# A change to a kernel

A Trainium2 kernel in raw Bass. Each change is traced through the code before it is run; then its result is given, and at the end why.

## The inputs

The reference program's inputs, by name, type and shape:

~~~text
L0_attn_a_x: float32 [8, 256, 512]
L0_attn_a_w_qkv: float32 [512, 768]
L0_attn_a_w_o: float32 [512, 512]
L0_attn_b_wq: float32 [512, 512]
L0_attn_b_wk: float32 [512, 128]
L0_attn_b_wv: float32 [512, 128]
L0_attn_b_wo: float32 [512, 512]
L0_ffn_gate_w: float32 [8, 512]
L0_ffn_base_w: float32 [512, 512]
L0_ffn_base_b: float32 [512]
L0_ffn_lora_A: float32 [8, 16, 512]
L0_ffn_lora_B: float32 [8, 512, 16]
~~~

## The kernel

This version passes the check below. Parts that the changes do not touch are left out, as marked.

~~~python
from contextlib import ExitStack
import concourse.bass as bass
from concourse import mybir
F32 = mybir.dt.float32
F32R = mybir.dt.float32r
U32 = mybir.dt.uint32
ALU = mybir.AluOpType
ACT = mybir.ActivationFunctionType
AX = mybir.AxisListType
P = 128
D = 512
NT = 16
NB = 8
NL = 2
SLOTS = NL * NB
LAST = 2 * SLOTS - 1
RING = 15
XR = 5
EPS = 1e-5
LOWEST = -3e38
SEMS = """axn oxn fxn at ft ah fh al fl nba nbf nga ngf nea nef npa npf nca ncf q0 q1 q2 qe0 qe1 qe2 sw0 sw1 sw2 rc0 rc1 rc2 rs0 rs1
rs2 ra0 ra1 ra2 rh0 rh1 rh2 rl0 rl1 rl2 vt ve st0 st1 st2 st3 sa m mz ml mt mc md0 md1 b ex sel pq pv oe0 oe1 xc
lc rp rd rr mu oh ol om ox fA fe fg fb fC fx xb mx mi mif gx gn w0 w1 te tw wf lw wt wh ll whi wlv wlp vz vinit half out0
out1 out2 out3 xl0 xl1 x0_0 x0_1 x1 x2 x3 x4 c_id c_trig c_km c_kr kr c_mask c_bias c_iota wd0 wd1 wd2 wd3 wd4 wd5 wd6 wd7 wl0 wl1 wl2 wl3 wl4 wl5 wl6 wl7 wl8
wl9 wl10 wl11 wl12 wl13 wl14 wl15 wl16"""
class Waits:
    def __init__(self, e):
        self.e, self.passed = e, {}
    def wait_ge(self, sem, value):
        if value > self.passed.get(id(sem), 0):
            self.passed[id(sem)] = value
            self.e.wait_ge(sem, value)
def hybrid_block_kernel(nc, x_in, wqa, woa, wqb, wob, wg, wb, wl, bias_in, trig_in, kmask_in, krow_in, iden_in,
                        mask_in, iota_in, sums, mid, out):
    with ExitStack() as ctx:
        def sb(name, shape, dt):
            return ctx.enter_context(nc.sbuf_tensor(name, shape, dt))
        def pb(name, shape):
            return ctx.enter_context(nc.psum_tensor(name, shape, F32))
        X = sb("X", [P, 2 * XR, D], F32)
# ... lines 41 to 45 left out
        WG = sb("WG", [P, 4, 272], F32R)
# ... lines 47 to 51 left out
        XH = sb("XH", [P, 4, D], F32R)
        XL = sb("XL", [P, 4, D], F32R)
        Qf = sb("Qf", [P, 6, 256], F32)
        Qs = sb("Qs", [P, 5, 256], F32)
        R = sb("R", [P, 9, 256], F32R)
        Rh = sb("Rh", [P, 4, 256], F32R)
        QK = sb("QK", [P, 4, 1536], F32R)
        V = sb("V", [P, 2, 2, 8, 32], F32)
        PT = sb("PT", [P, RING, 512], F32)
        EF = sb("EF", [P, 2, 2, 2, 128], F32)
        ND = sb("ND", [P, 2, 2, 2, 128], F32)
        Lc = sb("Lc", [P, 128], F32)
        OH = sb("OH", [P, 4, 2, 128], F32R)
        OL = sb("OL", [P, 4, 2, 128], F32R)
# ... lines 66 to 83 left out
        LH = sb("LH", [P, 256], F32R)
        LL = sb("LL", [P, 256], F32R)
# ... lines 86 to 92 left out
        def queries(p, k):
            return QK[0:k, p % 4, 0:1024].rearrange("r (j q t) -> r j q t", j=4, q=2)
        def keys(p, k):
            return QK[0:k, p % 4, 1024:1536].rearrange("r (a q t) -> r a q t", a=2, q=2)
        SA = [pb(f"SA{i}", [P, 512]) for i in range(2)]
        SB = [pb(f"SB{i}", [P, 512]) for i in range(2)]
        T = [pb(f"T{i}", [P, 512]) for i in range(4)]
        S = {name: ctx.enter_context(nc.semaphore("s_" + name)) for name in SEMS.split()}
        def cols(dram, c, n):
            return dram[c * P:(c + 1) * P, 0:n]
        wch = [(cols(wqa, c, 768), WQh[:, c, :], WQl[:, c, :], 768) for c in range(4)]
        wch += [(cols(woa, c, D), WOh[:, c, :], WOl[:, c, :], D) for c in range(4)]
        wch += [(cols(wg, c, 136), WG[:, c, 0:136], WG[:, c, 136:272], 136) for c in range(4)]
        wch += [(cols(wb, c, D), WBh[:, c, :], WBl[:, c, :], D) for c in range(4)]
        wch += [(cols(wl, 0, D), WLh[:, :], WLl[:, :], D)]
        wch += [(cols(wqb, c, 768), WQh[:, c, :], WQl[:, c, :], 768) for c in range(4)]
        wch += [(cols(wob, c, D), WOh[:, c, :], WOl[:, c, :], D) for c in range(4)]
# ... lines 110 to 116 left out
        def split_low(e, w, k):
            w.wait_ge(S["whi"], k + 1)
            e.tensor_tensor(wch[k][2], wland[k], wch[k][1].bitcast(F32), ALU.subtract).then_inc(
                S["wlv" if k < 4 else "wlp"], 1)
        def weight(w, k):
            if k < 4:
                w.wait_ge(S["wlv"], k + 1)
            else:
                w.wait_ge(S["wlp"], k - 3)
# ... lines 126 to 131 left out
        def xi(c, n):
            return n % 2 + 2 * int(c == "f")
        def xt(n):
            return 2 * (n // 2 % XR) + n % 2
# ... lines 136 to 169 left out
        def normalise(e, w, h):
            w.wait_ge(S["rr"], 32 * (h + 1))
            w.wait_ge(S["xc"], 16 * (h + 1))
            n = ND[:, 0, :, :, :].rearrange("p q j t -> p (q j t)")
            d = ND[:, 1, :, :, :].rearrange("p q j t -> p (q j t)")
            e.tensor_tensor(n, n, d, ALU.mult).then_inc(S["mu"], 1)
        def out_low(e, w, h):
# ... lines 177 to 181 left out
            e.tensor_tensor(OL[:, c, :, :].rearrange("p j q t -> p q j t"), ND[:, 0, :, :, :],
                            OH[:, c, :, :].rearrange("p j q t -> p q j t").bitcast(F32),
                            ALU.subtract).then_inc(S["ol"], 1)
        block = ctx.enter_context(nc.Block())
        @block.sync
        def _(e):
# ... lines 188 to 191 left out
            def sw(s, b):
                w.wait_ge(S[f"qe{b}"], s + 1)
                w.wait_ge(S[f"ra{b}"], s)
                e.dma_start(Qs[0:P:2, chunks(b), :], Qf[1:P:2, chunks(b), :]).then_inc(S[f"sw{b}"], 16)
                e.dma_start(Qs[1:P:2, chunks(b), :], Qf[0:P:2, chunks(b), :]).then_inc(S[f"sw{b}"], 16)
            def st(p, i):
                s, gg = divmod(p, 4)
                for b in ((0, 1), (2,), (0, 1, 2))[i]:
                    w.wait_ge(S[f"rl{b}" if i else f"rh{b}"], s + 1)
                w.wait_ge(S["b"], 6 * p - 18)
                rows, done = slice(32 * gg, 32 * gg + 32), S[f"st{gg}"]
                if i == 0:
                    e.dma_start(QK[0:64, gg, 0:1024].bitcast(F32), Rh[rows, :, :].rearrange("r c t -> r (c t)").unsqueeze(
                        1).to_broadcast([32, 2, 1024]).bitcast(F32)).then_inc(done, 16)
                elif i == 1:
                    e.dma_start(QK[0:64, gg, 1024:1536].bitcast(F32),
                                R[rows, 4:8, :].rearrange("r c t -> r (c t)").bitcast(F32)).then_inc(done, 16)
                else:
                    e.dma_start(QK[64:96, gg, :].bitcast(F32),
                                R[rows, 0:6, :].rearrange("r c t -> r (c t)").bitcast(F32)).then_inc(done, 16)
            def xc(h):
                w.wait_ge(S["oe0"], h + 1)
                w.wait_ge(S["oe1"], h + 1)
                w.wait_ge(S["rd"], 16 * h)
                e.dma_start(Lc[:, :], EF[1:P:8, :, :, :, :].rearrange("p o q j t -> p (o q j t)")).then_inc(S["lc"], 16)
                e.dma_start(ND[1:P:2, 0, :, :, :], EF[0:P:2, 1, :, :, :]).then_inc(S["xc"], 16)
            def xq(h):
                w.wait_ge(S["oe0"], h + 1)
                w.wait_ge(S["oe1"], h + 1)
                e.dma_start(ND[1:P:2, 0, :, :, :], EF[0:P:2, 1, :, :, :]).then_inc(S["xc"], 16)
                e.dma_start(ND[0:P:2, 1, :, :, :], EF[1:P:2, 0, :, :, :]).then_inc(S["lc"], 16)
            def rd(h):
                w.wait_ge(S["rp"], h + 1)
                w.wait_ge(S["rr"], 32 * h)
                e.dma_start(sums.rearrange("a (b c) -> (a b) c", c=128), Lc[:, :]).then_inc(S["rd"], 16)
            def rr(h):
                w.wait_ge(S["rd"], 16 * (h + 1))
                w.wait_ge(S["mu"], h)
                for o in range(2):
                    e.dma_start(ND[o:P:2, 1, :, :, :].rearrange("p q j t -> p (q j t)"), sums.rearrange(
                        "r (o x) -> o r x", o=2)[o].unsqueeze(1).to_broadcast([16, 4, 512])).then_inc(S["rr"], 16)
            def store(n):
                w.wait_ge(S["fx"], n + 1)
                w.wait_ge(S[f"out{n % 4}"], 16 * (n // 4))
                t = n % NT
                e.dma_start((out if n >= NT else mid)[t * P:(t + 1) * P, :], X[:, xt(n), :]).then_inc(S[f"out{n % 4}"], 16)
            def xl(s):
                for n in (2 * s - 2 * XR, 2 * s - 2 * XR + 1) + ((2 * s - NT, 2 * s - NT + 1) if s >= NB else ()):
# ... lines 240 to 244 left out
            for i in range(2):
                e.dma_start(X[:, i, :], x_in[P * i:P * i + P, :]).then_inc(S[f"x0_{i}"], 16)
            e.dma_start(iden[:, :], iden_in).then_inc(S["c_id"], 16)
            for k in range(4):
                e.dma_start(wland[k], wch[k][0]).then_inc(S[f"wl{k}"], 16)
            e.dma_start(trig[:, :, :].rearrange("p a t -> p (a t)"), trig_in).then_inc(S["c_trig"], 16)
            e.dma_start(kmask[:, :], kmask_in).then_inc(S["c_km"], 16)
            e.dma_start(mask[:, :], mask_in).then_inc(S["c_mask"], 16)
            e.dma_start(ND[96:100, 0, :, :, :].rearrange("r q j t -> r (q j t)"), krow_in).then_inc(S["c_kr"], 16)
            e.dma_start(X[:, 2:4, :], x_in[256:512, :].rearrange("(t p) d -> p t d", p=P)).then_inc(S["x1"], 16)
            for k in range(4, 17):
                e.dma_start(wland[k], wch[k][0]).then_inc(S[f"wl{k}"], 16)
# ... lines 257 to 298 left out
            xl(15); st(52, 0); st(53, 0); st(52, 2); st(53, 2); xc(24); st(54, 0); st(54, 2); st(54, 1); rd(24)
            sw(14, 2); rr(24); st(55, 0); st(55, 1); st(55, 2); sw(14, 0); xc(25); rd(25); sw(14, 1); rr(25)
            st(56, 1); store(22); store(23); st(57, 1); st(56, 0); st(57, 0); st(56, 2); st(57, 2); xc(26)
            st(58, 0); st(58, 2); st(58, 1); rd(26); sw(15, 2); rr(26); st(59, 0); st(59, 1); st(59, 2)
            sw(15, 0); xc(27); rd(27); rr(27); sw(15, 1); st(60, 1); store(24); store(25); st(61, 1); st(60, 0)
            st(61, 0); st(60, 2); st(61, 2); xc(28); st(62, 0); st(62, 2); st(62, 1); rd(28); rr(28); st(63, 0)
            st(63, 1); st(63, 2); xc(29); rd(29); store(26); rr(29); store(27); xc(30); rd(30); rr(30); xq(31)
            store(28); store(29); store(30); store(31)
            for i in range(4):
                w.wait_ge(S[f"out{i}"], 16 * (2 * NT // 4))
        @block.tensor
        def _(e):
            w = Waits(e)
            def front(c, n, t, free):
                w.wait_ge(S[c + "xn"], n + 1)
                w.wait_ge(S["c_id"], 16)
                if free[0]:
                    w.wait_ge(S[free[0]], free[1] + 1)
                for k in range(4):
                    ins = e.transpose(t[:, k * P:(k + 1) * P], xn[:, int(c == "f"), k * P:(k + 1) * P], iden[:, :])
                ins.then_inc(S[c + "t"], 1)
            def warm(n, c=256, t=SB[1]):
                w.wait_ge(S["vinit"], 1)
                for i in range(n):
                    e.matmul(t[:, 0:c], V[:, 0, 0, 0:4, :].rearrange("p g d -> p (g d)"),
                             V[:, :, :, :, :].rearrange("p s o g d -> p (s o g d)")[:, 0:c], start=True, stop=True,
                             skip_group_check=True)
            def qkv(s, b, k, t, free=("", 0)):
                weight(w, k if s < NB else 17 + k)
                w.wait_ge(S["al"], 2 * s + 2)
                if free[0]:
# ... lines 330 to 346 left out
            def A(p, i):
                s, gg = divmod(p, 4)
                k = 6 * p + i
                w.wait_ge(S[f"st{gg}"], 48 * (s + 1))
                w.wait_ge(S["m"], k - 1)
                t = SA[k % 2]
                if i >= 2:
                    e.matmul(t[:, :], queries(p, 96)[:, i - 2, 1, :], QK[0:96, gg, 1024:1536], start=True, stop=True,
                             skip_group_check=True).then_inc(S["sa"], 1)
                    return
                for j in range(2):
                    ins = e.matmul(t[:, j * 256:(j + 1) * 256].rearrange("p (a k) -> p a k", a=2),
                                   queries(p, 96)[:, 2 * i + j, 0, :], keys(p, 96)[:, :, 0, :], start=True, stop=True,
                                   skip_group_check=True)
                ins.then_inc(S["sa"], 1)
            def M2(p, t, free):
                w.wait_ge(S["m"], 6 * p + 6)
                w.wait_ge(S["mz"], 1)
                if free[0]:
                    w.wait_ge(S[free[0]], free[1] + 1)
                e.transpose(t[:, 0:128], nm[:, p % 2, :, :].rearrange("p r m -> p (r m)"), iden[:, :]).then_inc(S["mt"], 1)
            def B(u, i):
                p, k = u // 2, 3 * u + i
                w.wait_ge(S[f"md{p % 2}"], 32 * (p // 2 + 1))
                w.wait_ge(S["kr"], 4)
                w.wait_ge(S["ex"], k - 1)
                e.matmul(SB[k % 2][:, :].rearrange("p (j q) -> p j q", j=4), keys(p, 100)[:, u % 2, i // 2, :],
                         queries(p, 100)[:, :, min(i, 1), :], start=True, stop=True,
                         skip_group_check=True).then_inc(S["b"], 1)
            def PV(h, t0, free0, t1, free1):
                s, G = divmod(h, 2)
                w.wait_ge(S["ex"], 12 * h + 12)
                w.wait_ge(S["sel"], 8 * h + 8)
                w.wait_ge(S["ve"], s + 1)
                w.wait_ge(S["vinit"], 1)
                for free in (free0, free1):
                    if free[0]:
                        w.wait_ge(S[free[0]], free[1] + 1)
                for i in range(3):
                    for c in range(4):
                        u = 4 * h + c
                        ins = e.matmul((t0 if i == 0 else t1)[32 * c:32 * c + 32, :], V[:, s % 2, i // 2, 4 * G + c, :],
                                       PT[:, (3 * u + i) % RING, :], start=(i < 2), stop=(i != 1), skip_group_check=True)
                    if i == 0:
                        ins.then_inc(S["pq"], 1)
                ins.then_inc(S["pv"], 1)
            def oM(n, k, t, free=("", 0)):
                weight(w, 4 + k if n < NT else 21 + k)
                w.wait_ge(S["ol"], 2 * (n // 2) + 1 + k // 2 + int(n == 2 * NT - 1 and k > 1))
                if free[0]:
                    w.wait_ge(S[free[0]], free[1] + 1)
                h, low = OH[:, k, n % 2, :], OL[:, k, n % 2, :]
                e.matmul(t[:, :], h, WOh[:, k, :], start=(k == 0), stop=False, skip_group_check=True)
                e.matmul(t[:, :], h, WOl[:, k, :], start=False, stop=False, skip_group_check=True)
                ins = e.matmul(t[:, :], low, WOh[:, k, :], start=False, stop=(k == 3), skip_group_check=True)
                if k == 3:
                    ins.then_inc(S["om"], 1)
            def fA(n, k, t, free=("", 0)):
                weight(w, 8 + k)
                w.wait_ge(S["fl"], n + 1)
                if free[0]:
                    w.wait_ge(S[free[0]], free[1] + 1)
                e.matmul(t[:, 0:272], XH[:, 2 + n % 2, k * P:(k + 1) * P], WG[:, k, :], start=(k == 0), stop=False,
                         skip_group_check=True)
                ins = e.matmul(t[:, 136:272], XL[:, 2 + n % 2, k * P:(k + 1) * P], WG[:, k, 0:136], start=False,
                               stop=(k == 3), skip_group_check=True)
                if k == 3:
                    ins.then_inc(S["fA"], 1)
            def fB(n, k, t, free=("", 0)):
                weight(w, 12 + k)
                w.wait_ge(S["fl"], n + 1)
                if free[0]:
                    w.wait_ge(S[free[0]], free[1] + 1)
                xh, xl = XH[:, 2 + n % 2, k * P:(k + 1) * P], XL[:, 2 + n % 2, k * P:(k + 1) * P]
                e.matmul(t[:, :], xh, WBh[:, k, :], start=(k == 0), stop=False, skip_group_check=True)
                e.matmul(t[:, :], xh, WBl[:, k, :], start=False, stop=False, skip_group_check=True)
                ins = e.matmul(t[:, :], xl, WBh[:, k, :], start=False, stop=False, skip_group_check=True)
                if k == 3:
                    ins.then_inc(S["fb"], 1)
            def fW(s, t, free):
                w.wait_ge(S["lw"], s + 1)
                if free[0]:
                    w.wait_ge(S[free[0]], free[1] + 1)
                for i in range(2):
                    ins = e.transpose(t[:, i * P:(i + 1) * P], glo[:, i, 0:128], iden[:, :])
                ins.then_inc(S["wt"], 1)
            def fC(n, t):
                weight(w, 16)
                w.wait_ge(S["ll"], n // 2 + 1)
                i = n % 2
                e.matmul(t[:, :], LH[:, i * P:(i + 1) * P], WLh[:, :], start=False, stop=False, skip_group_check=True)
                e.matmul(t[:, :], LH[:, i * P:(i + 1) * P], WLl[:, :], start=False, stop=False, skip_group_check=True)
                e.matmul(t[:, :], LL[:, i * P:(i + 1) * P], WLh[:, :], start=False, stop=True,
                         skip_group_check=True).then_inc(S["fC"], 1)
# ... lines 441 to 593 left out
            M2(61, T[3], ("fg", 27)); fW(13, T[2], ("oe1", 29)); B(121, 0); A(62, 2); fB(26, 3, T[0]); B(121, 1)
            A(62, 3); B(121, 2); fB(27, 0, T[1], ("oe0", 29)); A(62, 4); fC(26, T[0]); fB(27, 1, T[1]); A(62, 5)
            B(122, 0); B(122, 1); A(63, 0); fB(27, 2, T[1]); B(122, 2); M2(62, T[3], ("ml", 61)); A(63, 1)
            B(123, 0); fB(27, 3, T[1]); fC(27, T[1]); B(123, 1); A(63, 2); oM(28, 0, T[2], ("ll", 13))
            B(123, 2); oM(28, 1, T[2]); A(63, 3); A(63, 4); oM(29, 0, T[0], ("fx", 26)); B(124, 0); A(63, 5)
            B(124, 1); oM(29, 1, T[0]); oM(28, 2, T[2]); oM(28, 3, T[2]); B(124, 2); oM(29, 2, T[0])
            M2(63, T[3], ("ml", 62)); B(125, 0); PV(30, T[1], ("fx", 27), T[2], ("ox", 28)); oM(29, 3, T[0])
            B(125, 1); B(125, 2); B(126, 0); warm(4, t=SA[0]); front("f", 28, T[3], ("ml", 63)); B(126, 1)
            B(126, 2); front("f", 29, T[1], ("oe0", 30)); B(127, 0); B(127, 1); fA(28, 0, T[0], ("ox", 29))
            fA(28, 1, T[0]); B(127, 2); fA(28, 2, T[0]); fA(28, 3, T[0]); fB(28, 0, T[2], ("oe1", 30))
            fA(29, 0, T[3], ("fl", 28)); fA(29, 1, T[3]); fA(29, 2, T[3]); fA(29, 3, T[3])
            PV(31, T[1], ("fl", 29), T[0], ("fg", 28)); fB(28, 1, T[2]); fB(28, 2, T[2]); fB(28, 3, T[2])
            fB(29, 0, T[3], ("fg", 29)); fW(14, T[0], ("oe1", 31)); fB(29, 1, T[3]); fB(29, 2, T[3])
            fC(28, T[2]); fB(29, 3, T[3]); fC(29, T[3]); oM(30, 0, T[1], ("oe0", 31)); oM(30, 1, T[1])
            oM(31, 0, T[0], ("ll", 14)); oM(31, 1, T[0]); warm(3, t=SA[0]); oM(30, 2, T[1]); oM(30, 3, T[1])
            oM(31, 2, T[0]); oM(31, 3, T[0]); warm(4, t=SA[0]); front("f", 30, T[2], ("fx", 28))
            warm(2, t=SA[0]); front("f", 31, T[3], ("fx", 29)); fA(30, 0, T[1], ("ox", 30)); fA(30, 1, T[1])
            fA(30, 2, T[1]); fA(30, 3, T[1]); fB(30, 0, T[0], ("ox", 31)); fB(30, 1, T[0])
            fA(31, 0, T[2], ("fl", 30)); fA(31, 1, T[2]); fA(31, 2, T[2]); fA(31, 3, T[2]); fB(30, 2, T[0])
            fB(30, 3, T[0]); fB(31, 0, T[3], ("fl", 31)); fB(31, 1, T[3]); fB(31, 2, T[3]); fB(31, 3, T[3])
            fW(15, T[1], ("fg", 30)); fC(30, T[0]); fC(31, T[3])
        @block.scalar
        def _(e):
            w = Waits(e)
            def copy(dst, src):
                return e.activation(dst, src, ACT.Copy)
            def high(c, n, t):
                w.wait_ge(S[c + "t"], n + 1)
                x_free(w, c, n)
                copy(XH[:, xi(c, n), :], t[:, :]).then_inc(S[c + "h"], 1)
            def wh(k):
                if k < 17:
# ... lines 626 to 631 left out
                if 21 <= k:
                    w.wait_ge(S["om"], 16)
                copy(wch[k][1], wland[k]).then_inc(S["whi"], 1)
            def qe(s, b, t):
                w.wait_ge(S[f"q{b}"], s + 1)
                w.wait_ge(S[f"sw{b}"], 32 * s)
                w.wait_ge(S[f"rc{b}"], s)
                if b == 2:
                    w.wait_ge(S["vt"], s)
                copy(Qf[:, 2 * b:2 * b + 2, :].rearrange("p c t -> p (c t)"), t[:, :]).then_inc(S[f"qe{b}"], 1)
            def ve(s, t):
                w.wait_ge(S["vt"], s + 1)
# ... lines 644 to 647 left out
            def rh(s, b):
                w.wait_ge(S[f"ra{b}"], s + 1)
                for gg in range(4):
                    w.wait_ge(S[f"st{gg}"], 48 * s)
                if b < 2:
                    copy(Rh[:, 2 * b:2 * b + 2, :], R[:, 2 * b:2 * b + 2, :].bitcast(F32)).then_inc(S[f"rh{b}"], 1)
                else:
                    w.wait_ge(S["c_km"], 16)
                    for a in range(2):
                        ins = e.activation(Kh[:, a, :], R[:, 8, :].bitcast(F32), ACT.Identity, scale=kmask[:, a:a + 1])
                    ins.then_inc(S["rh2"], 1)
            def mc(p, t):
                w.wait_ge(S["mt"], p + 1)
                w.wait_ge(S[f"md{p % 2}"], 32 * (p // 2))
                copy(mT[:, p % 2, 0, :], t[0:16, 0:128]).then_inc(S["mc"], 1)
            def mr(p):
                w.wait_ge(S["mc"], p + 1)
                w.wait_ge(S["b"], 6 * p - 18)
                e.dma_start(QK[96:98, p % 4, 0:1024].bitcast(F32),
                            mT[:, p % 2, 0, :].bitcast(F32)).then_inc(S[f"md{p % 2}"], 16)
                w.wait_ge(S["ml"], p + 1)
                e.dma_start(QK[98:100, p % 4, 0:1024].bitcast(F32),
                            mT[:, p % 2, 1, :].bitcast(F32)).then_inc(S[f"md{p % 2}"], 16)
            def ex(u, i):
                k = 3 * u + i
                w.wait_ge(S["b"], k + 1)
                if k >= RING:
                    w.wait_ge(S["pv"], (k - RING) // 12 + 1)
                elif k < 6:
                    w.wait_ge(S["wlv"], 4)
                else:
                    w.wait_ge(S["wlp"], k - 5 if k < 10 else k - 1)
                e.activation(PT[:, k % RING, :], SB[k % 2][:, :], ACT.Exp, scale=0.25).then_inc(S["ex"], 1)
            def oe(h, q, t):
                w.wait_ge(S["pv" if q else "pq"], h + 1)
                w.wait_ge(S["xc"], 16 * h)
                w.wait_ge(S["lc"], 16 * h)
                w.wait_ge(S["ol"], h)
                w.wait_ge(S["kr"], 4)
                src = t[:, :].rearrange("p (j o t) -> p o j t", j=2, o=2)
                copy(EF[:, :, q, :, :], src)
                if h == LAST:
                    copy(ND[:, :, q, :, :], src).then_inc(S[f"oe{q}"], 1)
                else:
                    copy(ND[:, 0, q, :, :], src[:, 0, :, :]).then_inc(S[f"oe{q}"], 1)
            def oh(h):
                s, G = divmod(h, 2)
                w.wait_ge(S["mu"], h + 1)
                w.wait_ge(S["om"], 2 * s)
                copy(OH[:, 2 * G:2 * G + 2, :, :].rearrange("p j q t -> p q j t"),
                     ND[:, 0, :, :, :]).then_inc(S["oh"], 1)
            def hq(h, q):
                s, G = divmod(h, 2)
                w.wait_ge(S["mu"], h + 1 + q)
                w.wait_ge(S["om"], 2 * s)
                copy(OH[:, 2 * G:2 * G + 2, q, :], ND[:, 0, q, :, :]).then_inc(S["oh"], 1)
            def norm(c, n):
                f, i, t = int(c == "f"), n % 2, xt(n)
                w.wait_ge(S["np" + c], n + 1)
                w.wait_ge(S[c + "t"], n)
                e.activation(nb[:, f, i:i + 1], nme[:, f, i:i + 1], ACT.Identity,
                             scale=rs[:, f, i:i + 1]).then_inc(S["nc" + c], 1)
                w.wait_ge(S["nc" + c], n + 1)
                e.activation(xn[:, f, :], X[:, t, :], ACT.Identity, bias=nb[:, f, i:i + 1],
                             scale=rs[:, f, i:i + 1]).then_inc(S[c + "xn"], 1)
            def krows():
                w.wait_ge(S["c_kr"], 16)
                for n in range(4):
                    copy(QK[96:100, n, 1024:1536],
                         ND[96:100, 0, :, :, :].rearrange("r q j t -> r (q j t)")).then_inc(S["kr"], 1)
            def fe(n, t):
                w.wait_ge(S["fA"], n + 1)
                w.wait_ge(S["wt"], n // 2)
                copy(glo[:, n % 2, :], t[:, 0:136]).then_inc(S["fe"], 1)
            def gate_exp(s):
                w.wait_ge(S["mi"], 2 * s + 2)
                w.wait_ge(S["tw"], s)
                for i in range(2):
                    e.activation(gx[:, i:i + 1], mx[:, i, 0:1], ACT.Exp, bias=mx[:, i, 1:2], scale=-1.0).then_inc(
                        S["gx"], 1)
                copy(mif[:, :, :], mi[:, :, 0:2]).then_inc(S["mif"], 1)
                w.wait_ge(S["gx"], 2 * s + 2)
                e.activation(gn[:, :], gx[:, :], ACT.Copy, bias=0.5, scale=0.5).then_inc(S["gn"], 1)
            def gw(s):
                w.wait_ge(S["w0"], s + 1)
                for i in range(2):
                    ins = e.activation(wsel[:, i, 1:2], gx[:, i:i + 1], ACT.Identity, scale=wsel[:, i, 0:1])
                ins.then_inc(S["w1"], 1)
            def lora_high(s, t):
                w.wait_ge(S["wt"], s + 1)
                w.wait_ge(S["fC"], 2 * s)
                copy(LH[:, :], t[:, 0:256]).then_inc(S["wh"], 1)
# ... lines 740 to 824 left out
            mr(59); oe(28, 0, T[3]); oe(28, 1, T[1]); ex(117, 0); ex(117, 1); ex(117, 2); norm("f", 26)
            ex(118, 0); ex(118, 1); norm("f", 27); high("f", 26, T[0]); ex(118, 2); ex(119, 0)
            high("f", 27, T[3]); ex(119, 1); ex(119, 2); mc(60, T[1]); fe(26, T[2]); mr(60); fe(27, T[3])
            oh(28); gate_exp(13); oe(29, 1, T[2]); gw(13); ex(120, 0); oe(29, 0, T[1]); ex(120, 1); ex(120, 2)
            mc(61, T[3]); lora_high(13, T[2]); ex(121, 0); mr(61); ex(121, 1); ex(121, 2); ex(122, 0)
            ex(122, 1); ex(122, 2); mc(62, T[3]); ex(123, 0); mr(62); ex(123, 1); ex(123, 2); oh(29); ex(124, 0)
            ex(124, 1); ex(124, 2); mc(63, T[3]); mr(63); oe(30, 0, T[1]); oe(30, 1, T[2]); ex(125, 0)
            ex(125, 1); norm("f", 28); ex(125, 2); ex(126, 0); norm("f", 29); ex(126, 1); high("f", 28, T[3])
            ex(126, 2); ex(127, 0); high("f", 29, T[1]); ex(127, 1); ex(127, 2); fe(28, T[0]); fe(29, T[3])
            oh(30); gate_exp(14); gw(14); oe(31, 1, T[0]); oe(31, 0, T[1]); lora_high(14, T[0]); hq(31, 0)
            hq(31, 1); norm("f", 30); norm("f", 31); high("f", 30, T[2]); high("f", 31, T[3]); fe(30, T[1])
            fe(31, T[2]); gate_exp(15); gw(15); lora_high(15, T[1])
        @block.vector
        def _(e):
            w = Waits(e)
            def split_low_v(k):
                split_low(e, w, k)
            def low(c, n, t):
                w.wait_ge(S[c + "h"], n + 1)
                x_free(w, c, n)
                e.tensor_tensor(XL[:, xi(c, n), :], t[:, :], XH[:, xi(c, n), :].bitcast(F32),
                                ALU.subtract).then_inc(S[c + "l"], 1)
            def stats(c, n):
                f, i, t = int(c == "f"), n % 2, xt(n)
                s = n // 2
                if c == "f":
                    w.wait_ge(S["ox"], n + 1)
                elif n < 2:
                    w.wait_ge(S[f"x0_{n}"], 16)
                elif s < XR:
                    w.wait_ge(S[f"x{s}"], 16)
                else:
                    w.wait_ge(S[f"xl{s % 2}"], 16 * ((s - XR) // 2 + 1))
                e.bn_stats(st6[:, f, i, :], X[:, t, :]).then_inc(S["nb" + c], 1)
                w.wait_ge(S["nb" + c], n + 1)
                e.bn_aggr(mv[:, f, i, :], st6[:, f, i, :]).then_inc(S["ng" + c], 1)
                w.wait_ge(S["ng" + c], n + 1)
                w.wait_ge(S["np" + c], n - 1)
                w.wait_ge(S[c + "xn"], n - 1)
                e.tensor_scalar(nme[:, f, i:i + 1], mv[:, f, i, 0:1], -1.0, None, ALU.mult)
                e.tensor_scalar(ve_[:, f, i:i + 1], mv[:, f, i, 1:2], EPS, None, ALU.add).then_inc(S["ne" + c], 1)
            def Am(p, i):
                k = 6 * p + i
                w.wait_ge(S["sa"], k + 1)
                w.wait_ge(S["mz"], 1)
                if i == 0:
                    w.wait_ge(S["mt"], p - 1)
                w.wait_ge(S["c_mask"], 16)
                n = 128 if i < 2 else 256
                for j in range(512 // n):
                    a, h, q = (j % 2, 2 * i + j // 2, 0) if i < 2 else (j, i - 2, 1)
                    x = SA[k % 2][:, j * n:(j + 1) * n]
                    ins = e.tensor_tensor_reduce(x, x, mask[:, 256 - n:256], 1.0, LOWEST, ALU.add, ALU.max,
                                                 nm[:, p % 2, 0, 8 * a + 2 * h + q:8 * a + 2 * h + q + 1])
                ins.then_inc(S["m"], 1)
            def ml(p, t):
                w.wait_ge(S["mc"], p + 1)
                e.tensor_tensor(mT[:, p % 2, 1, :], t[0:16, 0:128], mT[:, p % 2, 0, :].bitcast(F32),
                                ALU.subtract).then_inc(S["ml"], 1)
            def rc(s, b):
                rope_rc(e, w, s, b)
            def rs_(s, b):
                rope_rs(e, w, s, b)
            def ra(s, b):
                rope_ra(e, w, s, b)
            def rl(s, b):
                rope_rl(e, w, s, b)
            def rp(h):
                w.wait_ge(S["lc"], 16 * (h + 1))
                e.reciprocal(Lc[:, :], Lc[:, :]).then_inc(S["rp"], 1)
            def rq(h, q):
                w.wait_ge(S["xc"], 16 * (h + 1))
                w.wait_ge(S["lc"], 16 * (h + 1))
                e.reciprocal(ND[:, 1, q, :, :], ND[:, 1, q, :, :]).then_inc(S["rp"], 1)
            def mq(h, q):
                w.wait_ge(S["rp"], h + 1 + q)
                e.tensor_tensor(ND[:, 0, q, :, :], ND[:, 0, q, :, :], ND[:, 1, q, :, :], ALU.mult).then_inc(S["mu"], 1)
            def lq(h, q):
                G = h % 2
                w.wait_ge(S["oh"], h + 1 + q)
                w.wait_ge(S["ol"], h + q)
                e.tensor_tensor(OL[:, 2 * G:2 * G + 2, q, :], ND[:, 0, q, :, :],
                                OH[:, 2 * G:2 * G + 2, q, :].bitcast(F32), ALU.subtract).then_inc(S["ol"], 1)
            def mu(h):
                normalise(e, w, h)
            def ol(h):
                out_low(e, w, h)
            def ox(n, t):
                w.wait_ge(S["om"], n + 1)
                e.tensor_tensor(X[:, xt(n), :], t[:, :], X[:, xt(n), :], ALU.add).then_inc(S["ox"], 1)
            def fE(n, t):
                w.wait_ge(S["fe"], n + 1)
                e.tensor_tensor(glo[:, n % 2, :], t[:, 136:272], glo[:, n % 2, :], ALU.add).then_inc(S["fg"], 1)
            def fG(s):
                w.wait_ge(S["fg"], 2 * s + 2)
                w.wait_ge(S["w1"], s)
                for i in range(2):
                    e.max(mx[:, i, :], glo[:, i, 128:136]).then_inc(S["mx"], 1)
                for i in range(2):
                    w.wait_ge(S["mx"], 2 * s + i + 1)
                    e.max_index(mi[:, i, :], mx[:, i, :], glo[:, i, 128:136]).then_inc(S["mi"], 1)
            def gr(s):
                w.wait_ge(S["gn"], s + 1)
                e.reciprocal(wsel[:, :, 0], gn[:, :]).then_inc(S["w0"], 1)
                w.wait_ge(S["c_iota"], 16)
                w.wait_ge(S["mif"], s + 1)
                w.wait_ge(S["wf"], s)
                e.tensor_tensor(tw.rearrange("p i k x -> p (i k) x"), iota[:, :].unsqueeze(1).to_broadcast([P, 4, 8]),
                                mif.rearrange("p i k -> p (i k)").unsqueeze(2).to_broadcast([P, 4, 8]),
                                ALU.is_equal).then_inc(S["te"], 1)
            def lora_low(s, t):
                w.wait_ge(S["wh"], s + 1)
                w.wait_ge(S["fC"], 2 * s)
                e.tensor_tensor(LL[:, :], t[:, 0:256], LH[:, :].bitcast(F32), ALU.subtract).then_inc(S["ll"], 1)
            def fx(n, t):
                w.wait_ge(S["fC"], n + 1)
                w.wait_ge(S["xb"], n + 1)
                e.tensor_tensor(X[:, xt(n), :], t[:, :], X[:, xt(n), :], ALU.add).then_inc(S["fx"], 1)
# ... lines 943 to 996 left out
            ox(26, T[1]); stats("f", 26); ml(59, T[0]); ox(27, T[2]); stats("f", 27); Am(60, 0); Am(60, 1)
            rp(28); Am(60, 2); Am(60, 3); Am(60, 4); low("f", 26, T[0]); Am(60, 5); Am(61, 0)
            low("f", 27, T[3]); ml(60, T[1]); Am(61, 1); fE(26, T[2]); Am(61, 2); Am(61, 3); fE(27, T[3])
            fG(13); gr(13); Am(61, 4); Am(61, 5); Am(62, 0); Am(62, 1); ml(61, T[3]); Am(62, 2)
            lora_low(13, T[2]); rp(29); Am(62, 3); Am(62, 4); fx(26, T[0]); Am(62, 5); Am(63, 0); Am(63, 1)
            ml(62, T[3]); fx(27, T[1]); Am(63, 2); Am(63, 3); Am(63, 4); Am(63, 5); ox(28, T[2]); stats("f", 28)
            ml(63, T[3]); ox(29, T[0]); stats("f", 29); rp(30); low("f", 28, T[3]); low("f", 29, T[1])
            fE(28, T[0]); fE(29, T[3]); fG(14); gr(14); lora_low(14, T[0]); rq(31, 0); fx(28, T[2])
            fx(29, T[3]); rq(31, 1); mq(31, 0); mq(31, 1); lq(31, 0); lq(31, 1); ox(30, T[1]); stats("f", 30)
            ox(31, T[0]); stats("f", 31); low("f", 30, T[2]); low("f", 31, T[3]); fE(30, T[1]); fE(31, T[2])
            fG(15); gr(15); lora_low(15, T[1]); fx(30, T[0]); fx(31, T[3])
        @block.gpsimd
        def _(e):
            w = Waits(e)
            def power(c, n, m=1):
                f, i = int(c == "f"), n % 2
                w.wait_ge(S["ne" + c], n + m)
                w.wait_ge(S[c + "xn"], n + m - 2)
                e.tensor_tensor(rs[:, f, i:i + m], ve_[:, f, i:i + m], half[:, 0:m], ALU.pow).then_inc(S["np" + c], m)
            def addbias(n):
                w.wait_ge(S["c_bias"], 16)
                w.wait_ge(S["fxn"], n + 1)
                t = xt(n)
                e.tensor_tensor(X[:, t, :], X[:, t, :], bias[:, :], ALU.add).then_inc(S["xb"], 1)
            def causal(u, i):
                k = 3 * u + i
                blk = PT[:, k % RING, :].rearrange("p (j q) -> p j q", j=4)
                w.wait_ge(S["ex"], k + 1)
                e.affine_select(out=blk, in_=blk, compare_op=ALU.is_ge, fill=0.0, base=0,
                                pattern=[[0, 4], [1, 128]], channel_multiplier=-1).then_inc(S["sel"], 1)
            def rc(s, b):
                rope_rc(e, w, s, b)
            def rs_(s, b):
                rope_rs(e, w, s, b)
            def ra(s, b):
                rope_ra(e, w, s, b)
            def rl(s, b):
                rope_rl(e, w, s, b)
            def mu(h):
                normalise(e, w, h)
            def ol(h):
                out_low(e, w, h)
            def gt(s):
                w.wait_ge(S["te"], s + 1)
                w.wait_ge(S["w1"], s + 1)
                t4 = tw.rearrange("p i k x -> p (i k) x")
                e.tensor_tensor(t4, t4, wsel.rearrange("p i k -> p (i k)").unsqueeze(2).to_broadcast([P, 4, 8]),
                                ALU.mult).then_inc(S["tw"], 1)
            def fH(s):
                w.wait_ge(S["tw"], s + 1)
                w.wait_ge(S["wt"], s)
                e.tensor_tensor(wf[:, :, :], tw[:, :, 0, :], tw[:, :, 1, :], ALU.add).then_inc(S["wf"], 1)
                w.wait_ge(S["wf"], s + 1)
                lo = glo[:, :, 0:128].rearrange("p i (a r) -> p i a r", r=16)
                e.tensor_tensor(lo, lo, wf[:, :, :].unsqueeze(3).to_broadcast([P, 2, 8, 16]),
                                ALU.mult).then_inc(S["lw"], 1)
# ... lines 1053 to 1122 left out
            ra(15, 2); gt(12); ra(15, 0); fH(12); causal(112, 0); causal(112, 2); causal(113, 0); rl(15, 0)
            causal(113, 2); rc(15, 1); causal(114, 0); mu(27); rs_(15, 1); causal(114, 2); causal(115, 0)
            ol(27); ra(15, 1); causal(115, 2); causal(116, 0); rl(15, 1); causal(116, 2); causal(117, 0)
            power("f", 26, 2); causal(117, 2); addbias(26); causal(118, 0); addbias(27); causal(118, 2)
            causal(119, 0); causal(119, 2); mu(28); ol(28); gt(13); fH(13); causal(120, 0); causal(120, 2)
            causal(121, 0); causal(121, 2); causal(122, 0); causal(122, 2); causal(123, 0); mu(29)
            causal(123, 2); ol(29); causal(124, 0); causal(124, 2); causal(125, 0); power("f", 28, 2)
            addbias(28); causal(125, 2); causal(126, 0); addbias(29); causal(126, 2); causal(127, 0)
            causal(127, 2); mu(30); ol(30); gt(14); fH(14); power("f", 30); power("f", 31); addbias(30)
            addbias(31); gt(15); fH(15)
_IN = ["x", "wqa", "woa", "wqb", "wob", "wg", "wb", "wl", "bias", "trig", "kmask", "krow", "iden", "mask", "iota"]
def kernel(L0_attn_a_x, L0_attn_a_w_qkv, L0_attn_a_w_o, L0_attn_b_wq, L0_attn_b_wk, L0_attn_b_wv,
           L0_attn_b_wo, L0_ffn_gate_w, L0_ffn_base_w, L0_ffn_base_b, L0_ffn_lora_A, L0_ffn_lora_B):
    import numpy as np
    import concourse.bacc as bacc
    from concourse.bass_utils import run_bass_kernel_spmd
# ... lines 1139 to 1174 left out
    args = [nc.dram_tensor("in_" + n, arrays[n].shape, mybir.dt.from_np(arrays[n].dtype),
                           kind="ExternalInput").ap() for n in _IN]
    out = nc.dram_tensor("out_0", (2048, 512), F32, kind="ExternalOutput").ap()
    sums = nc.dram_tensor("sums", (16, 1024), F32, kind="Internal").ap()
    mid = nc.dram_tensor("mid", (2048, 512), F32, kind="Internal").ap()
# ... lines 1180 to 1183 left out
~~~

## The check

Each version is built for the chip and then run in the instruction-level simulator with its race detector on. The run must end, and the outputs must be finite and agree with the reference within bounds. A version can fail by a data race, a semaphore race, a deadlock, NaN or inf, wrong values, a read of memory that it has not written, or a refusal by the build. The simulator fills memory that was never written with NaN and refuses most reads of bytes that still belong to an earlier tile.

## Change 1, to the kernel above

~~~diff
--- before.py
+++ after.py
@@ -21,7 +21,7 @@
 SEMS = """axn oxn fxn at ft ah fh al fl nba nbf nga ngf nea nef npa npf nca ncf q0 q1 q2 qe0 qe1 qe2 sw0 sw1 sw2 rc0 rc1 rc2 rs0 rs1
 rs2 ra0 ra1 ra2 rh0 rh1 rh2 rl0 rl1 rl2 vt ve st0 st1 st2 st3 sa m mz ml mt mc md0 md1 b ex sel pq pv oe0 oe1 xc
 lc rp rd rr mu oh ol om ox fA fe fg fb fC fx xb mx mi mif gx gn w0 w1 te tw wf lw wt wh ll whi wlv wlp vz vinit half out0
-out1 out2 out3 xl0 xl1 x0_0 x0_1 x1 x2 x3 x4 c_id c_trig c_km c_kr kr c_mask c_bias c_iota wd0 wd1 wd2 wd3 wd4 wd5 wd6 wd7 wl0 wl1 wl2 wl3 wl4 wl5 wl6 wl7 wl8
+out1 out2 out3 xq0 xq1 xl0 xl1 x0_0 x0_1 x1 x2 x3 x4 c_id c_trig c_km c_kr kr c_mask c_bias c_iota wd0 wd1 wd2 wd3 wd4 wd5 wd6 wd7 wl0 wl1 wl2 wl3 wl4 wl5 wl6 wl7 wl8
 wl9 wl10 wl11 wl12 wl13 wl14 wl15 wl16"""
 class Waits:
     def __init__(self, e):
@@ -100,6 +100,7 @@
         S = {name: ctx.enter_context(nc.semaphore("s_" + name)) for name in SEMS.split()}
         def cols(dram, c, n):
             return dram[c * P:(c + 1) * P, 0:n]
+        NL_ = Qs[:, 0:4, :].rearrange("p (o q) (j t) -> p o q j t", o=2, j=2)
         wch = [(cols(wqa, c, 768), WQh[:, c, :], WQl[:, c, :], 768) for c in range(4)]
         wch += [(cols(woa, c, D), WOh[:, c, :], WOl[:, c, :], D) for c in range(4)]
         wch += [(cols(wg, c, 136), WG[:, c, 0:136], WG[:, c, 136:272], 136) for c in range(4)]
@@ -215,11 +216,10 @@
                 w.wait_ge(S["rd"], 16 * h)
                 e.dma_start(Lc[:, :], EF[1:P:8, :, :, :, :].rearrange("p o q j t -> p (o q j t)")).then_inc(S["lc"], 16)
                 e.dma_start(ND[1:P:2, 0, :, :, :], EF[0:P:2, 1, :, :, :]).then_inc(S["xc"], 16)
-            def xq(h):
-                w.wait_ge(S["oe0"], h + 1)
-                w.wait_ge(S["oe1"], h + 1)
-                e.dma_start(ND[1:P:2, 0, :, :, :], EF[0:P:2, 1, :, :, :]).then_inc(S["xc"], 16)
-                e.dma_start(ND[0:P:2, 1, :, :, :], EF[1:P:2, 0, :, :, :]).then_inc(S["lc"], 16)
+            def xq(h, q):
+                w.wait_ge(S[f"oe{q}"], h + 1)
+                e.dma_start(NL_[1:P:2, 0, q, :, :], EF[0:P:2, 1, q, :, :]).then_inc(S[f"xq{q}"], 16)
+                e.dma_start(NL_[0:P:2, 1, q, :, :], EF[1:P:2, 0, q, :, :]).then_inc(S[f"xq{q}"], 16)
             def rd(h):
                 w.wait_ge(S["rp"], h + 1)
                 w.wait_ge(S["rr"], 32 * h)
@@ -302,7 +302,7 @@
             st(58, 0); st(58, 2); st(58, 1); rd(26); sw(15, 2); rr(26); st(59, 0); st(59, 1); st(59, 2)
             sw(15, 0); xc(27); rd(27); rr(27); sw(15, 1); st(60, 1); store(24); store(25); st(61, 1); st(60, 0)
             st(61, 0); st(60, 2); st(61, 2); xc(28); st(62, 0); st(62, 2); st(62, 1); rd(28); rr(28); st(63, 0)
-            st(63, 1); st(63, 2); xc(29); rd(29); store(26); rr(29); store(27); xc(30); rd(30); rr(30); xq(31)
+            st(63, 1); st(63, 2); xc(29); rd(29); store(26); rr(29); store(27); xc(30); rd(30); rr(30); xq(31, 0); xq(31, 1)
             store(28); store(29); store(30); store(31)
             for i in range(4):
                 w.wait_ge(S[f"out{i}"], 16 * (2 * NT // 4))
@@ -317,10 +317,10 @@
                 for k in range(4):
                     ins = e.transpose(t[:, k * P:(k + 1) * P], xn[:, int(c == "f"), k * P:(k + 1) * P], iden[:, :])
                 ins.then_inc(S[c + "t"], 1)
-            def warm(n, c=256, t=SB[1]):
+            def warm(n, c=256):
                 w.wait_ge(S["vinit"], 1)
                 for i in range(n):
-                    e.matmul(t[:, 0:c], V[:, 0, 0, 0:4, :].rearrange("p g d -> p (g d)"),
+                    e.matmul(SB[1][:, 0:c], V[:, 0, 0, 0:4, :].rearrange("p g d -> p (g d)"),
                              V[:, :, :, :, :].rearrange("p s o g d -> p (s o g d)")[:, 0:c], start=True, stop=True,
                              skip_group_check=True)
             def qkv(s, b, k, t, free=("", 0)):
@@ -597,21 +597,20 @@
             B(123, 0); fB(27, 3, T[1]); fC(27, T[1]); B(123, 1); A(63, 2); oM(28, 0, T[2], ("ll", 13))
             B(123, 2); oM(28, 1, T[2]); A(63, 3); A(63, 4); oM(29, 0, T[0], ("fx", 26)); B(124, 0); A(63, 5)
             B(124, 1); oM(29, 1, T[0]); oM(28, 2, T[2]); oM(28, 3, T[2]); B(124, 2); oM(29, 2, T[0])
-            M2(63, T[3], ("ml", 62)); B(125, 0); PV(30, T[1], ("fx", 27), T[2], ("ox", 28)); oM(29, 3, T[0])
-            B(125, 1); B(125, 2); B(126, 0); warm(4, t=SA[0]); front("f", 28, T[3], ("ml", 63)); B(126, 1)
-            B(126, 2); front("f", 29, T[1], ("oe0", 30)); B(127, 0); B(127, 1); fA(28, 0, T[0], ("ox", 29))
-            fA(28, 1, T[0]); B(127, 2); fA(28, 2, T[0]); fA(28, 3, T[0]); fB(28, 0, T[2], ("oe1", 30))
-            fA(29, 0, T[3], ("fl", 28)); fA(29, 1, T[3]); fA(29, 2, T[3]); fA(29, 3, T[3])
-            PV(31, T[1], ("fl", 29), T[0], ("fg", 28)); fB(28, 1, T[2]); fB(28, 2, T[2]); fB(28, 3, T[2])
-            fB(29, 0, T[3], ("fg", 29)); fW(14, T[0], ("oe1", 31)); fB(29, 1, T[3]); fB(29, 2, T[3])
-            fC(28, T[2]); fB(29, 3, T[3]); fC(29, T[3]); oM(30, 0, T[1], ("oe0", 31)); oM(30, 1, T[1])
-            oM(31, 0, T[0], ("ll", 14)); oM(31, 1, T[0]); warm(3, t=SA[0]); oM(30, 2, T[1]); oM(30, 3, T[1])
-            oM(31, 2, T[0]); oM(31, 3, T[0]); warm(4, t=SA[0]); front("f", 30, T[2], ("fx", 28))
-            warm(2, t=SA[0]); front("f", 31, T[3], ("fx", 29)); fA(30, 0, T[1], ("ox", 30)); fA(30, 1, T[1])
-            fA(30, 2, T[1]); fA(30, 3, T[1]); fB(30, 0, T[0], ("ox", 31)); fB(30, 1, T[0])
-            fA(31, 0, T[2], ("fl", 30)); fA(31, 1, T[2]); fA(31, 2, T[2]); fA(31, 3, T[2]); fB(30, 2, T[0])
-            fB(30, 3, T[0]); fB(31, 0, T[3], ("fl", 31)); fB(31, 1, T[3]); fB(31, 2, T[3]); fB(31, 3, T[3])
-            fW(15, T[1], ("fg", 30)); fC(30, T[0]); fC(31, T[3])
+            M2(63, T[3], ("ml", 62)); B(125, 0); B(125, 1); PV(30, T[1], ("fx", 27), T[2], ("ox", 28)); oM(29, 3, T[0])
+            B(125, 2); B(126, 0); front("f", 28, T[3], ("ml", 63)); B(126, 1); B(126, 2); B(127, 0); B(127, 1)
+            B(127, 2); fA(28, 0, T[0], ("ox", 29)); fA(28, 1, T[0]); fA(28, 2, T[0]); fA(28, 3, T[0])
+            PV(31, T[1], ("oe0", 30), T[3], ("fl", 28)); front("f", 29, T[0], ("fg", 28))
+            fB(28, 0, T[2], ("oe1", 30)); fB(28, 1, T[2]); fB(28, 2, T[2]); fA(29, 0, T[1], ("oe0", 31)); fA(29, 1, T[1])
+            fA(29, 2, T[1]); fA(29, 3, T[1]); fB(28, 3, T[2]); oM(30, 0, T[3], ("oe1", 31)); oM(30, 1, T[3])
+            oM(30, 2, T[3]); oM(30, 3, T[3]); oM(31, 0, T[1], ("fg", 29)); oM(31, 1, T[1]); oM(31, 2, T[1])
+            oM(31, 3, T[1]); fB(29, 0, T[0], ("fl", 29)); front("f", 30, T[3], ("ox", 30)); fW(14, T[1], ("ox", 31))
+            fB(29, 1, T[0]); fA(30, 0, T[1], ("ll", 14)); fA(30, 1, T[1]); fA(30, 2, T[1]); fA(30, 3, T[1])
+            fB(29, 2, T[0]); front("f", 31, T[3], ("fl", 30)); fB(29, 3, T[0]); fC(28, T[2])
+            fA(31, 0, T[3], ("fl", 31)); fA(31, 1, T[3]); fA(31, 2, T[3]); fA(31, 3, T[3]); fC(29, T[0])
+            fB(30, 0, T[2], ("fx", 28)); fB(30, 1, T[2]); fB(30, 2, T[2]); fB(30, 3, T[2])
+            fB(31, 0, T[0], ("fx", 29)); fB(31, 1, T[0]); fW(15, T[1], ("fg", 30)); fB(31, 2, T[0]); fB(31, 3, T[0])
+            fC(30, T[2]); fC(31, T[0])
         @block.scalar
         def _(e):
             w = Waits(e)
@@ -682,12 +681,16 @@
                 w.wait_ge(S["pv" if q else "pq"], h + 1)
                 w.wait_ge(S["xc"], 16 * h)
                 w.wait_ge(S["lc"], 16 * h)
-                w.wait_ge(S["ol"], h)
                 w.wait_ge(S["kr"], 4)
+                if h == LAST:
+                    for b in range(3):
+                        w.wait_ge(S[f"ra{b}"], SLOTS)
+                else:
+                    w.wait_ge(S["ol"], h)
                 src = t[:, :].rearrange("p (j o t) -> p o j t", j=2, o=2)
                 copy(EF[:, :, q, :, :], src)
                 if h == LAST:
-                    copy(ND[:, :, q, :, :], src).then_inc(S[f"oe{q}"], 1)
+                    copy(NL_[:, :, q, :, :], src).then_inc(S[f"oe{q}"], 1)
                 else:
                     copy(ND[:, 0, q, :, :], src[:, 0, :, :]).then_inc(S[f"oe{q}"], 1)
             def oh(h):
@@ -700,7 +703,7 @@
                 s, G = divmod(h, 2)
                 w.wait_ge(S["mu"], h + 1 + q)
                 w.wait_ge(S["om"], 2 * s)
-                copy(OH[:, 2 * G:2 * G + 2, q, :], ND[:, 0, q, :, :]).then_inc(S["oh"], 1)
+                copy(OH[:, 2 * G:2 * G + 2, q, :], NL_[:, 0, q, :, :]).then_inc(S["oh"], 1)
             def norm(c, n):
                 f, i, t = int(c == "f"), n % 2, xt(n)
                 w.wait_ge(S["np" + c], n + 1)
@@ -828,12 +831,12 @@
             oh(28); gate_exp(13); oe(29, 1, T[2]); gw(13); ex(120, 0); oe(29, 0, T[1]); ex(120, 1); ex(120, 2)
             mc(61, T[3]); lora_high(13, T[2]); ex(121, 0); mr(61); ex(121, 1); ex(121, 2); ex(122, 0)
             ex(122, 1); ex(122, 2); mc(62, T[3]); ex(123, 0); mr(62); ex(123, 1); ex(123, 2); oh(29); ex(124, 0)
-            ex(124, 1); ex(124, 2); mc(63, T[3]); mr(63); oe(30, 0, T[1]); oe(30, 1, T[2]); ex(125, 0)
-            ex(125, 1); norm("f", 28); ex(125, 2); ex(126, 0); norm("f", 29); ex(126, 1); high("f", 28, T[3])
-            ex(126, 2); ex(127, 0); high("f", 29, T[1]); ex(127, 1); ex(127, 2); fe(28, T[0]); fe(29, T[3])
-            oh(30); gate_exp(14); gw(14); oe(31, 1, T[0]); oe(31, 0, T[1]); lora_high(14, T[0]); hq(31, 0)
-            hq(31, 1); norm("f", 30); norm("f", 31); high("f", 30, T[2]); high("f", 31, T[3]); fe(30, T[1])
-            fe(31, T[2]); gate_exp(15); gw(15); lora_high(15, T[1])
+            ex(124, 1); ex(124, 2); mc(63, T[3]); mr(63); ex(125, 0); oe(30, 0, T[1]); ex(125, 1)
+            oe(30, 1, T[2]); norm("f", 28); ex(125, 2); ex(126, 0); ex(126, 1); high("f", 28, T[3]); ex(126, 2)
+            ex(127, 0); ex(127, 1); ex(127, 2); fe(28, T[0]); norm("f", 29); oe(31, 0, T[1]); oe(31, 1, T[3])
+            high("f", 29, T[0]); oh(30); hq(31, 0); fe(29, T[1]); gate_exp(14); hq(31, 1); gw(14); norm("f", 30)
+            high("f", 30, T[3]); lora_high(14, T[1]); norm("f", 31); fe(30, T[1]); high("f", 31, T[3])
+            fe(31, T[3]); gate_exp(15); gw(15); lora_high(15, T[1])
         @block.vector
         def _(e):
             w = Waits(e)
@@ -893,17 +896,16 @@
                 w.wait_ge(S["lc"], 16 * (h + 1))
                 e.reciprocal(Lc[:, :], Lc[:, :]).then_inc(S["rp"], 1)
             def rq(h, q):
-                w.wait_ge(S["xc"], 16 * (h + 1))
-                w.wait_ge(S["lc"], 16 * (h + 1))
-                e.reciprocal(ND[:, 1, q, :, :], ND[:, 1, q, :, :]).then_inc(S["rp"], 1)
+                w.wait_ge(S[f"xq{q}"], 32)
+                e.reciprocal(NL_[:, 1, q, :, :], NL_[:, 1, q, :, :]).then_inc(S["rp"], 1)
             def mq(h, q):
                 w.wait_ge(S["rp"], h + 1 + q)
-                e.tensor_tensor(ND[:, 0, q, :, :], ND[:, 0, q, :, :], ND[:, 1, q, :, :], ALU.mult).then_inc(S["mu"], 1)
+                e.tensor_tensor(NL_[:, 0, q, :, :], NL_[:, 0, q, :, :], NL_[:, 1, q, :, :], ALU.mult).then_inc(S["mu"], 1)
             def lq(h, q):
                 G = h % 2
                 w.wait_ge(S["oh"], h + 1 + q)
                 w.wait_ge(S["ol"], h + q)
-                e.tensor_tensor(OL[:, 2 * G:2 * G + 2, q, :], ND[:, 0, q, :, :],
+                e.tensor_tensor(OL[:, 2 * G:2 * G + 2, q, :], NL_[:, 0, q, :, :],
                                 OH[:, 2 * G:2 * G + 2, q, :].bitcast(F32), ALU.subtract).then_inc(S["ol"], 1)
             def mu(h):
                 normalise(e, w, h)
@@ -1000,11 +1002,11 @@
             fG(13); gr(13); Am(61, 4); Am(61, 5); Am(62, 0); Am(62, 1); ml(61, T[3]); Am(62, 2)
             lora_low(13, T[2]); rp(29); Am(62, 3); Am(62, 4); fx(26, T[0]); Am(62, 5); Am(63, 0); Am(63, 1)
             ml(62, T[3]); fx(27, T[1]); Am(63, 2); Am(63, 3); Am(63, 4); Am(63, 5); ox(28, T[2]); stats("f", 28)
-            ml(63, T[3]); ox(29, T[0]); stats("f", 29); rp(30); low("f", 28, T[3]); low("f", 29, T[1])
-            fE(28, T[0]); fE(29, T[3]); fG(14); gr(14); lora_low(14, T[0]); rq(31, 0); fx(28, T[2])
-            fx(29, T[3]); rq(31, 1); mq(31, 0); mq(31, 1); lq(31, 0); lq(31, 1); ox(30, T[1]); stats("f", 30)
-            ox(31, T[0]); stats("f", 31); low("f", 30, T[2]); low("f", 31, T[3]); fE(30, T[1]); fE(31, T[2])
-            fG(15); gr(15); lora_low(15, T[1]); fx(30, T[0]); fx(31, T[3])
+            ml(63, T[3]); ox(29, T[0]); stats("f", 29); rp(30); low("f", 28, T[3]); fE(28, T[0]); low("f", 29, T[0])
+            rq(31, 0); mq(31, 0); lq(31, 0); fE(29, T[1]); fG(14); rq(31, 1); mq(31, 1); gr(14); lq(31, 1)
+            ox(30, T[3]); stats("f", 30); ox(31, T[1]); stats("f", 31); low("f", 30, T[3]); lora_low(14, T[1])
+            fE(30, T[1]); low("f", 31, T[3]); fx(28, T[2]); fE(31, T[3]); fG(15); fx(29, T[0]); gr(15)
+            lora_low(15, T[1]); fx(30, T[2]); fx(31, T[0])
         @block.gpsimd
         def _(e):
             w = Waits(e)
@@ -1126,10 +1128,10 @@
             power("f", 26, 2); causal(117, 2); addbias(26); causal(118, 0); addbias(27); causal(118, 2)
             causal(119, 0); causal(119, 2); mu(28); ol(28); gt(13); fH(13); causal(120, 0); causal(120, 2)
             causal(121, 0); causal(121, 2); causal(122, 0); causal(122, 2); causal(123, 0); mu(29)
-            causal(123, 2); ol(29); causal(124, 0); causal(124, 2); causal(125, 0); power("f", 28, 2)
-            addbias(28); causal(125, 2); causal(126, 0); addbias(29); causal(126, 2); causal(127, 0)
-            causal(127, 2); mu(30); ol(30); gt(14); fH(14); power("f", 30); power("f", 31); addbias(30)
-            addbias(31); gt(15); fH(15)
+            causal(123, 2); ol(29); causal(124, 0); causal(124, 2); power("f", 28)
+            causal(125, 0); causal(125, 2); power("f", 29); causal(126, 0); causal(126, 2); causal(127, 0)
+            causal(127, 2); addbias(28); addbias(29); mu(30); ol(30); gt(14); fH(14); power("f", 30); power("f", 31)
+            addbias(30); addbias(31); gt(15); fH(15)
 _IN = ["x", "wqa", "woa", "wqb", "wob", "wg", "wb", "wl", "bias", "trig", "kmask", "krow", "iden", "mask", "iota"]
 def kernel(L0_attn_a_x, L0_attn_a_w_qkv, L0_attn_a_w_o, L0_attn_b_wq, L0_attn_b_wk, L0_attn_b_wv,
            L0_attn_b_wo, L0_ffn_gate_w, L0_ffn_base_w, L0_ffn_base_b, L0_ffn_lora_A, L0_ffn_lora_B):
~~~

### Trace

1. Hunks in order.
- SEMS: adds `xq0`, `xq1`.
- `NL_`: new view of `Qs[:, 0:4, :]`, shape [P,2,2,2,128], the same as `ND`.
- `xq(h, q)`: split per q, writes `NL_`, waits `oe{q}`, adds 32 to `xq{q}`; `xc` and `lc` lose their last increment.
- Sync list: `xq(31, 0); xq(31, 1)`.
- `warm`: loses `t`; the tail calls are removed.
- PE tail: reordered, T[0..3] reassigned.
- `oe`: for h = 31 the `ol` wait is replaced by `ra0..2 >= 16`, and the copy goes to `NL_`.
- `hq`, `rq`, `mq`, `lq`: use `NL_`; `rq` waits `xq{q} >= 32`.
- ScalarE, VectorE and GpSimd tails reordered; `power("f", 28, 2)` split in two.

2. `NL_` as memory. It is 4×256 floats, inside the 5×256 of `Qs`, F32 in SBUF, so legal for ScalarE, VectorE and DMA. `sw` writes `Qs` after waiting `ra{b} >= s`, so `ra` marks the end of its use by the rope stage. `oe(31, q)` waits `ra{b} >= 16` for all b. `rope_rs` and `rope_ra` are left out. `oe(31, q)` writes both o of `NL_[:, :, q]` on all partitions, `xq(31, q)` overwrites half after `oe{q} >= 32`, and `rq` reads after `xq{q} >= 32`. Every byte is written before it is read. Only two DMAs feed each new semaphore and the wait is for their full sum.

3. `EF` reuse. `oe(31, q)` waits `xc >= 496` and `lc >= 496`, the totals after `xc(30)`, whose two DMAs are the previous readers. That closes it.

4. Deadlock check, PE against the others, early tail. `ex(125,0)` is k = 375 and waits `b >= 376`, `pv >= 360//12+1 = 31`, that is PV(30). PE now issues B(125,0), B(125,1), then PV(30). B(125,1) is k = 376 and waits `ex >= 375`, met by `ex(124,2)` (k = 374). PV(30) waits `ex >= 372`, `sel >= 248` (through `causal(123,2)`), `fx >= 28`, `ox >= 29`. `ox(28)` comes after `Am(63,5)` and needs `om >= 29`, from `oM(28,3)` earlier on PE. No cycle. `B(125,2)` needs `ex >= 376`, which follows PV(30).

5. `front("f",28)` needs `norm("f",28)`, which needs `npf >= 29`. `power("f",28)` now precedes `causal(125,0)` and needs `nef >= 29` from `stats("f",28)`, which is reachable. `power("f",29)` follows `causal(125,2)`, which needs `ex >= 378`; `ex(125,2)` follows `norm("f",28)` on ScalarE and needs B(125,2). `norm("f",29)` sits after `ex(127,2)` and `fe(28)`, all fed by PE work ahead of PV(31). PV(31) needs `sel >= 256` from `causal(127,2)`, after `power("f",29)`, whose `stats("f",29)` needs only `oM(29,3)`. All of it resolves.

6. Later tail. `low("f",29)` needs `high("f",29)`, after `oe(31,*)` and `front("f",29)` (free `fg >= 29`, from `fE(28)` just before). `oh(30)` needs `mu(30)` on GpSimd, fed by `rr(30)` and `rp(30)`. `oM(30,2)` waits `ol >= 32` from `lq(31,0)`, which precedes `fE(29)`; `fA(29)` is ahead of it on PE. `oM(31,0)` waits `fg >= 30`. `oM(31,2)` waits `ol >= 33` from `lq(31,1)`, behind `gr(14)`, which needs `gate_exp(14)`, which needs `fG(14)`; `hq(31,1)` needs `mq(31,1)`, ahead of `gr(14)`. `fW(14)` needs `fH(14)` ← `gt(14)` ← `gw(14)` ← `gr(14)`. `fA(30,0)` waits `ll >= 15` and `fl >= 31`; `lora_low(14)` follows `low("f",30)`, and `lora_high(14)` needs only `fW(14)` and `fC >= 28`. `x_free` is left out. No cycle appears in the printed waits.

7. PSUM banks in the tail.
- T[3]: M2(63), front 28 (`ml`), PV(31) (`fl >= 29`), oM30 (`oe1 >= 32`), front 30 (`ox >= 31`), front 31 (`fl >= 31`), fA31 (`fl >= 32`).
- T[1]: PV30, PV31 (`oe0 >= 31`), fA29 (`oe0 >= 32`), oM31 (`fg >= 30`), fW14 (`ox >= 32`), fA30 (`ll >= 15`), fW15 (`fg >= 31`).
- T[0]: oM29, fA28 (`ox >= 30`), front 29 (`fg >= 29`), fB29 (`fl >= 30`), fB31 (`fx >= 30`).
- T[2]: PV30, fB28 (`oe1 >= 31`), fB30 (`fx >= 29`).
Each writer waits for the last reader, and the readers name matching banks.

8. Semaphore `mu`, incremented by GpSimd `mu(30)` (to 31 in the intended order) and by VectorE `mq(31,0)` (to 32). Question: is `mq(31,0)` still after `mu(30)`? Before the change `oe(31,q)` waited `ol >= 31`, which implies `ol(30)`, hence `mu(30)` on the same queue; `xq`, `rq` and `mq` hung from that. Now `mq(31,0)` waits `rp >= 32` ← `rq(31,0)` ← `xq0` ← `oe(31,0)`. The DMAs of `xq(31,0)` are issued after `rr(30)`, whose wait is `mu >= 30`, i.e. `mu(29)` only. VectorE instructions ahead of `rq(31,0)`: `low("f",29)` ← `high("f",29)`, which on ScalarE comes before `oh(30)`. On PE, PV(31) depends on `causal(127,2)`, which precedes `mu(30)` on GpSimd. No chain runs from `mu(30)` to `mq(31,0)`.

9. Consequence. `oh(30)` waits `mu >= 31`. Either GpSimd `mu(30)` or VectorE `mq(31,0)` can lift the count from 30 to 31. `mu(30)` waits behind `addbias(29)` (`fxn >= 30`) and two chained DMA rounds `rd(30)`, `rr(30)`, and nothing makes `mq(31,0)` wait for `mu(30)` itself, so its place is not fixed against the VectorE increment. If `mq(31,0)` lands first, `oh(30)` copies `ND[:, 0]` before the multiply. The wait can be met by different increments, and the read of `ND` in `oh(30)` has only this wait to order it after the write in `normalise`. `hq(31,0)` (`mu >= 32`) needs both increments and is sound.

10. The other shared counters. `ol`: `lq(31,0)` waits `ol >= 31`, so it follows `ol(30)`. `oh`, `rp`: single engine each. `OH` columns 2:4 in `hq(31,0)` wait `om >= 30`, after `oM(29,3)`; `oh(30)` writes columns 0:2 under the same wait. `glo` slot 0: `fe(30)` waits `wt >= 15`, after `fW(14)`. `LH`: `lora_high(15)` waits `fC >= 30`. `npf`: both single increments come from GpSimd in order. These hold.

11. Weighing. The build has nothing new to refuse beyond two semaphores, no deadlock shows, and PSUM hand-overs close. The removal of `w.wait_ge(S["ol"], h)` for h = 31, together with the move of `oe(31, q)` ahead of `oh(30)` on ScalarE, leaves the `mu` increments of GpSimd and VectorE unordered on every schedule, and the wait `mu >= 31` in `oh(30)` is ambiguous. A data race on `ND` could follow from it, but only through that wait. The forecast is a semaphore race on `mu`.

Verdict before the run: it fails with a semaphore race (chance of passing: 10 in 100).

### Result

The version failed with a semaphore race.

~~~text
SemaphoreRace: DVE (I-12027) increments semaphore 169:s_mu from 31 to 32 and is not ordered after Activation (I-9083)'s wait for it >= 31, which can be met by Pool (I-13576) (incremented it to 31) and also by this update: on hardware the wait may pass after either.
~~~

## Trying a fix

Steps 8 and 9 found it: DVE I-12027 is `mq(31, 0)`, Activation I-9083 is `oh(30)`'s wait for 31 and Pool I-13576 is `mu(30)`. The repair here orders the `s_mu` increment to 32 after Pool's; `mq` is the narrowest place, following `lq`'s wait on `ol`.

~~~diff
--- before.py
+++ after.py
@@ -901,4 +901,5 @@
             def mq(h, q):
                 w.wait_ge(S["rp"], h + 1 + q)
+                w.wait_ge(S["mu"], h + q)
                 e.tensor_tensor(NL_[:, 0, q, :, :], NL_[:, 0, q, :, :], NL_[:, 1, q, :, :], ALU.mult).then_inc(S["mu"], 1)
             def lq(h, q):
~~~

`mq(31, 0)` now waits for `mu` at 31, so its increment follows all 31 that `oh(30)` counts; `mq(31, 1)` waits for 32. The new risk is a cycle, but `mu(30)` needs `rp(30)`, `rr(30)`, `norm("f", 29)` and `causal(127, 2)`, none of them behind `mq(31, 0)`. The `ol` counter already has such a wait. What remains is a second fault in the reordered tail or in left-out code such as `x_free`. Chance of passing: 84 in 100.

The patched version passed the check.

The run confirms that one wait in `mq` clears the message and that no further fault appears in the simulator; the patched version was not run on a chip. It cures the fault. `mq(31, 0)` gives up overlap with GpSimd `mu(30)`, though `lq(31, 0)` right behind it already waited for `ol(30)`. A semaphore of its own in `mq` and `hq` would keep that overlap. Whether `mq(31, 1)` needs its wait for 32 was not tested alone.

## Why change 1 failed

The deciding rule is about waits for at least a count: an increment that the wait did not count is safe if it is ordered after the wait, or after the increments that the wait counted.

Before the change, `w.wait_ge(S["ol"], h)` in `oe` gave the second order. It put `oe(31, q)`, and through `xq` and `rq` also `mq(31, 0)`, behind `ol(30)` and `mu(30)`. The code settles that a chip can be harmed: if `mq(31, 0)` finishes first, `oh(30)` can copy `ND[:, 0]` before or during the multiply.

The trace in hindsight. Steps 8 and 9 decided it, and the message confirms them. Step 2 rested on the left-out `rope_rs` and `rope_ra`, step 6 on `x_free`, and the `ol` and `OH` checks of step 10 partly on the left-out `out_low`. The patched version differs from the failing one only by the wait in `mq`, so its pass in the simulator agrees with the findings on `NL_`, the PSUM banks and the tail order. The possible `ND` race of step 11 went through the `mu` wait and is closed with it.

To carry over. When a wait is dropped, for example because data moved to a new buffer, list the counting semaphores that more than one engine or DMA increments downstream of it. Check for each wait on them that any increment it does not count is ordered after the wait or after the increments it does count.
